# A change to a kernel

A Trainium2 kernel in Tile for eight cores. Each change is traced through the code before it is run; then its result is given, and at the end why.

## The inputs

From the reference program:

~~~python
kernel_name = 'mk_seq_preln_d1_jaxref_r4_206d28'
~~~

The reference program's inputs, by name, type and shape, before any split over the cores:

~~~text
L0_attn_x: bfloat16 [8, 1024, 256]
L0_attn_Wqkv: bfloat16 [256, 768]
L0_attn_Wo: bfloat16 [256, 256]
L0_attn_bo: bfloat16 [256]
L0_ffn_cn_w1: bfloat16 [256, 256]
L0_ffn_cn_b1: bfloat16 [256]
L0_ffn_cn_w2: bfloat16 [256, 128]
L0_ffn_cn_b2: bfloat16 [128]
L0_ffn_cn_w3: bfloat16 [128, 64]
L0_ffn_cn_b3: bfloat16 [64]
L0_ffn_cn_w4: bfloat16 [64, 1]
L0_ffn_cn_b4: bfloat16 [1]
L0_ffn_gc_w1: bfloat16 [256, 128]
L0_ffn_gc_b1: bfloat16 [128]
L0_ffn_gc_w2: bfloat16 [128, 64]
L0_ffn_gc_b2: bfloat16 [64]
L0_ffn_gc_w3: bfloat16 [64, 1]
L0_ffn_gc_b3: bfloat16 [1]
L0_ffn_adaptive_range: bfloat16 [1]
~~~

## The kernel

This version passes the check below.

~~~python
from contextlib import ExitStack
import ml_dtypes
import numpy as np
from concourse import bass, mybir
from concourse.libnrt import get_dma_mask_from_physical, logical_to_physical_core_id, PhysicalAddress
BF = mybir.dt.bfloat16
F32 = mybir.dt.float32
ACT = mybir.ActivationFunctionType
ALU = mybir.AluOpType
T, C, H, D = 1024, 256, 16, 16
G = 4
EPS = 1e-5
def input_shard_spec():
    return {"L0_attn_x": (("core_a", "core_b", "hbm"), None, None)}
def _constants():
    half = D // 2
    inv = 1.0 / 10000.0 ** (np.arange(half, dtype=np.float64) / half)
    ang = np.arange(T, dtype=np.float64)[None, :] * inv[:, None]
    cos = np.repeat(np.cos(ang), 2, axis=0)
    sin = np.repeat(np.sin(ang), 2, axis=0)
    sin[0::2] *= -1.0
    trig = np.tile(np.concatenate([cos, sin], axis=0), (4, 1))
    bf = ml_dtypes.bfloat16
    return trig.astype(bf), np.eye(128).astype(bf)
def kernel(tc, ins, outs):
    nc = tc.nc
    out = outs[0]
    trig_np, eye_np = _constants()
    trig_d = nc.inline_tensor(trig_np, name="c_trig")
    eye_d = nc.inline_tensor(eye_np, name="c_eye")
    I = {k.replace("L0_", ""): v for k, v in ins.items()}
    with (
        tc.sbuf_pool(name="const", bufs=1) as cp,
        tc.sbuf_pool(name="work", bufs=3) as wp,
        tc.psum_pool(name="ps", bufs=1) as pp,
        ExitStack() as stack,
    ):
        sp = stack.enter_context(tc.psum_pool(name="scores", bufs=3))
        nc.scalar.preload_act_table_set("natural_log_exp_and_others")
        xv = I["attn_x"][0].rearrange("(t p) c -> p t c", p=128)
        x = cp.tile([128, 8, C], BF, name="x")
        nc.sync.dma_start(out=x[:, 0:4, :], in_=xv[:, 0:4, :])
        wqkv = cp.tile([128, 2, 768], BF, name="wqkv")
        nc.scalar.dma_start(out=wqkv[:], in_=I["attn_Wqkv"][:, :].rearrange("(k p) n -> p k n", p=128))
        eye = cp.tile([128, 128], BF, name="eye")
        nc.sync.dma_start(out=eye[:], in_=eye_d[:, :])
        trig = cp.tile([128, T], BF, name="trig")
        nc.scalar.dma_start(out=trig[:], in_=trig_d[:, :])
        nc.sync.dma_start(out=x[:, 4:8, :], in_=xv[:, 4:8, :])
        def load(key, shape, view):
            t = cp.tile(shape, BF, name="w_" + key)
            nc.sync.dma_start(out=t[:], in_=view)
            return t
        wo = load("wo", [128, 2, C], I["attn_Wo"][:, :].rearrange("(k p) n -> p k n", p=128))
        w1 = load("w1", [128, 2, C], I["ffn_cn_w1"][:, :].rearrange("(k p) n -> p k n", p=128))
        w2 = load("w2", [128, 2, 128], I["ffn_cn_w2"][:, :].rearrange("(k p) n -> p k n", p=128))
        w3 = load("w3", [128, 64], I["ffn_cn_w3"][:, :])
        w4 = cp.tile([128, 2], BF, name="w4")
        nc.gpsimd.memset(w4[:], 0.0)
        b3 = cp.tile([128, 1], BF, name="b3")
        for j in range(2):
            nc.sync.dma_start(out=w4[64 * j : 64 * j + 64, j : j + 1], in_=I["ffn_cn_w4"][:, :])
            nc.sync.dma_start(
                out=b3[64 * j : 64 * j + 64, :], in_=I["ffn_cn_b3"][:].rearrange("(p o) -> p o", o=1)
            )
        b1 = load("b1", [128, 2], I["ffn_cn_b1"][:].rearrange("(k p) -> p k", p=128))
        b2 = load("b2", [128, 1], I["ffn_cn_b2"][:].rearrange("(p o) -> p o", o=1))
        b4 = load("b4", [128, 1], I["ffn_cn_b4"][:].partition_broadcast(128))
        g1 = load("g1", [128, 2, 128], I["ffn_gc_w1"][:, :].rearrange("(k p) n -> p k n", p=128))
        g2 = load("g2", [128, 64], I["ffn_gc_w2"][:, :])
        g3 = load("g3", [64, 1], I["ffn_gc_w3"][:, :])
        gb1 = load("gb1", [128, 1], I["ffn_gc_b1"][:].rearrange("(p o) -> p o", o=1))
        gb2 = load("gb2", [64, 1], I["ffn_gc_b2"][:].rearrange("(p o) -> p o", o=1))
        gb3 = load("gb3", [128, 1], I["ffn_gc_b3"][:].partition_broadcast(128))
        ar = load("ar", [128, 1], I["ffn_adaptive_range"][:].partition_broadcast(128))
        bo = load("bo", [128, C], I["attn_bo"][:].partition_broadcast(128))
        wq = cp.tile([128, 2, H, 32], BF, name="wq")
        wk = cp.tile([128, 2, H, 32], BF, name="wk")
        V = cp.tile([128, 8, H, 32], BF, name="V")
        xn = cp.tile([128, 8, C], BF, name="xn")
        xnT = cp.tile([128, 2, T], BF, name="xnT")
        Qa = cp.tile([128, G, T], BF, name="Qa")
        Ka = cp.tile([128, G, T], BF, name="Ka")
        Kr = cp.tile([128, G, T], BF, name="Kr")
        On = cp.tile([128, 8, C], BF, name="On")
        recs = cp.tile([128, 8, H], F32, name="recs")
        OT = cp.tile([128, 2, T], BF, name="OT")
        xb = cp.tile([128, 8, C], F32, name="xb")
        x1 = cp.tile([128, 8, C], F32, name="x1")
        x0 = cp.tile([128, 8, C], BF, name="x0")
        x0T = cp.tile([128, 2, T], BF, name="x0T")
        j0 = cp.tile([128, 8, C], BF, name="j0")
        n0 = cp.tile([128, 8, C], BF, name="n0")
        AB = cp.tile([128, 8, 2 * C], BF, name="AB")
        warm = cp.tile([128, 512], BF, name="warm")
        one = cp.tile([128, 1], BF, name="one")
        nc.gpsimd.memset(one[:], 1.0)
        ones = cp.tile([128, 1], BF, name="ones")
        nc.gpsimd.memset(ones[:], 1.0 / T)
        eps = cp.tile([128, 1], F32, name="eps")
        nc.gpsimd.memset(eps[:], EPS)
        tri = cp.tile([128, 2, 128], BF, name="tri")
        nc.gpsimd.memset(tri[:], 1.0)
        nc.gpsimd.affine_select(
            tri[:], tri[:], pattern=[[0, 2], [1, 128]], compare_op=ALU.is_ge, fill=0.0, base=0, channel_multiplier=-1
        )
        vcopy = nc.vector.tensor_copy
        def ln_stats(src, t0, n):
            mv = wp.tile([128, n, 2], F32, name="bnmv", bufs=3)
            for i in range(n):
                st = wp.tile([128, 6], F32, name="bnst", bufs=3)
                nc.vector.bn_stats(st[:], src[:, t0 + i, :])
                nc.vector.bn_aggr(mv[:, i, :], st[:])
            return mv
        def ln_apply(src, dst, t0, n, mv):
            r = wp.tile([128, n], F32, name="rstd", bufs=3)
            nc.scalar.activation(r[:], mv[:, :, 1], ACT.Ln, bias=eps[:])
            nc.scalar.activation(r[:], r[:], ACT.Exp, scale=-0.5)
            for i in range(n):
                nc.vector.tensor_scalar(
                    dst[:, t0 + i, :], src[:, t0 + i, :], mv[:, i, 0:1], r[:, i : i + 1], ALU.subtract, ALU.mult
                )
        misc_from = [(pp, "misc", 1)]
        I32 = mybir.dt.int32
        def ln_newton(src, dst, t0, n, mv, between={}):
            u = wp.tile([128, n], F32, name="nv", bufs=3)
            nc.vector.tensor_scalar(u[:], mv[:, :, 1], EPS, 0.5, ALU.add, ALU.mult)
            y = wp.tile([128, n], F32, name="ny", bufs=3)
            nc.vector.tensor_scalar(y[:].bitcast(I32), u[:].bitcast(I32), 1, None, ALU.logical_shift_right)
            nc.vector.tensor_scalar(y[:].bitcast(I32), y[:].bitcast(I32), -1, 0x5F3759DF - (1 << 22), ALU.mult, ALU.add)
            t = wp.tile([128, n], F32, name="nt", bufs=3)
            for it in range(2):
                nc.vector.tensor_tensor(t[:], y[:], y[:], ALU.mult)
                if it + 1 in between:
                    between[it + 1]()
                nc.vector.tensor_tensor(t[:], t[:], u[:], ALU.mult)
                nc.vector.scalar_tensor_tensor(y[:], t[:], 1.5, y[:], ALU.subtract, ALU.mult)
            for i in range(n):
                nc.vector.tensor_scalar(
                    dst[:, t0 + i, :], src[:, t0 + i, :], mv[:, i, 0:1], y[:, i : i + 1], ALU.subtract, ALU.mult
                )
        def misc(shape, dt, name):
            pool, tag, bufs = misc_from[0]
            return pool.tile(shape, dt, name=name, tag=tag, bufs=bufs)
        def transposes(src, dstT, t0, n, eng):
            ps = misc([128, 2, n, 128], BF, "tp")
            for i in range(n):
                for k in range(2):
                    nc.tensor.transpose(ps[:, k, i, :], src[:, t0 + i, k * 128 : (k + 1) * 128], eye[:])
            eng(dstT[:, :, t0 * 128 : (t0 + n) * 128], ps[:].rearrange("p k a b -> p k (a b)"))
        def project(w, dst, g, qt, ps):
            sl = slice(qt * 512, (qt + 1) * 512)
            for k in range(2):
                nc.tensor.matmul(
                    ps, w[:, k, 4 * g : 4 * g + 4, :].rearrange("p h d -> p (h d)"), xnT[:, k, sl],
                    start=(k == 0), stop=(k == 1),
                )
            nc.vector.tensor_tensor(dst[:, g, sl], ps, trig[:, sl], ALU.mult)
        swap = [i ^ 16 for i in range(32)]
        def rotate_k(g, c0, w):
            ks = wp.tile([128, 512], BF, name="ks", bufs=2)
            nc.vector.stream_shuffle(ks[:, 0:w], Ka[:, g, c0 : c0 + w], mask=swap)
            nc.vector.tensor_tensor(Kr[:, g, c0 : c0 + w], Ka[:, g, c0 : c0 + w], ks[:, 0:w], ALU.add)
        def project_k(g, qt, ps):
            project(wk, Ka, g, qt, ps)
            rotate_k(g, qt * 512, 512)
        def values(t, n, ps, eng):
            for j in range(n):
                for k in range(2):
                    nc.tensor.matmul(
                        ps[:, j, :], xnT[:, k, (t + j) * 128 : (t + j + 1) * 128], wqkv[:, k, 512:768],
                        start=(k == 0), stop=(k == 1),
                    )
            eng(V[:, t : t + n, :, 0:16], ps.rearrange("p j (h d) -> p j h d", d=16))
        def f_q(g, qt):
            return lambda: project(wq, Qa, g, qt, misc([128, 512], F32, "qp")[:])
        def f_k(g, qt):
            return lambda: project_k(g, qt, misc([128, 512], F32, "kp")[:])
        def f_v(t):
            return lambda: values(t, 2, misc([128, 2, C], F32, "vp")[:], vcopy)
        def units(qt):
            d = 4 * qt
            u = [[(kb, 0, 512, 0)] for kb in range(d)]
            return u + [[(d, 0, 512, 0)], [(d + 1, 128, 384, 0), (d + 3, 384, 128, 384)], [(d + 2, 256, 256, 0)]]
        order = [(0, 0), (1, 0), (0, 1), (1, 1), (2, 0), (3, 0), (2, 1), (3, 1)]
        steps = [(g, qt, u, i) for g, qt in order for i, u in enumerate(units(qt))]
        Ps, Os, osbs = {}, {}, {}
        def scores(s, pair):
            g, qt, unit, _ = steps[s]
            S = sp.tile([128, 2, 512], F32, name="S", tag="S", bufs=3)
            P = wp.tile([128, 2, 512], BF, name="P", bufs=8)
            Ps[s, pair] = P
            for kb, c0, w, off in unit:
                for j in range(2):
                    r = 32 * (2 * pair + j)
                    nc.tensor.matmul(
                        S[:, j, off : off + w],
                        Kr[r : r + 32, g, kb * 128 : (kb + 1) * 128],
                        Qa[r : r + 32, g, qt * 512 + c0 : qt * 512 + 512],
                        start=True, stop=True, skip_group_check=True,
                    )
            width = sum(u[2] for u in unit)
            nc.scalar.activation(P[:, :, 0:width], S[:, :, 0:width], ACT.Exp, scale=D**-0.5)
            for kb, c0, w, off in unit:
                if kb >= 4 * qt and s >= len(steps) - 2:
                    blk = P[:, :, off : off + 128]
                    nc.vector.tensor_tensor(blk, blk, tri[:], ALU.mult)
                elif kb >= 4 * qt:
                    blk = P[:, :, off : off + 128]
                    nc.gpsimd.affine_select(
                        blk, blk, pattern=[[0, 2], [1, 128]], compare_op=ALU.is_ge, fill=0.0,
                        base=0, channel_multiplier=-1,
                    )
        def weighted(s):
            g, qt, unit, i = steps[s]
            if i == 0:
                Os[g, qt] = pp.tile([128, 512], F32, name="O", tag="O", bufs=1)
            O = Os[g, qt]
            n = len(units(qt))
            for kb, c0, w, off in unit:
                for pair in range(2):
                    P = Ps[s, pair]
                    for j in range(2):
                        h = 2 * pair + j
                        nc.tensor.matmul(
                            O[32 * h : 32 * h + 32, c0:512], V[:, kb, 4 * g + h, :], P[:, j, off : off + w],
                            start=(i == 0), stop=(i == n - 1), skip_group_check=True,
                            tile_position=(0, 32 * h),
                        )
            return i == n - 1
        def normalize(g, t, osb, n):
            ps = misc([128, n, 4, 32], BF, "ot")
            for i in range(n):
                nc.tensor.transpose(
                    ps[:, i, :, :].rearrange("p h d -> p (h d)"), osb[:, i * 128 : (i + 1) * 128], eye[:]
                )
            rec = recs[:, t : t + n, 4 * g : 4 * g + 4].unsqueeze(3)
            nc.vector.reciprocal(rec, ps[:, :, :, 16:17])
            nc.vector.tensor_tensor(
                On[:, t : t + n, 64 * g : 64 * g + 64].rearrange("p t (h d) -> p t h d", d=16),
                ps[:, :, :, 0:16], rec.to_broadcast([128, n, 4, 16]), ALU.mult,
            )
        def flip(k, t, n, eng):
            ps = misc([128, n, 128], BF, "flip")
            for i in range(n):
                nc.tensor.transpose(ps[:, i, :], On[:, t + i, k * 128 : (k + 1) * 128], eye[:])
            eng(OT[:, k, t * 128 : (t + n) * 128], ps[:].rearrange("p a b -> p (a b)"))
        def finish_group(g, qt):
            osbs[g, qt] = wp.tile([128, 512], BF, name="osb", bufs=2)
            vcopy(osbs[g, qt][:], Os[g, qt][:])
        def out_proj(t, ks, dst):
            ps = misc([128, 2, C], F32, "yp")
            for j in range(2):
                for k in ks:
                    nc.tensor.matmul(
                        ps[:, j, :], OT[:, k, (t + j) * 128 : (t + j + 1) * 128], wo[:, k, :],
                        start=(k == ks[0]), stop=(k == ks[-1]),
                    )
            nc.vector.tensor_tensor(dst[:, t : t + 2, :], ps[:], xb[:, t : t + 2, :], ALU.add)
        def twist(t):
            q = [x0[:, t : t + 2, 64 * m : 64 * m + 64] for m in range(4)]
            z = [j0[:, t : t + 2, 64 * m : 64 * m + 64] for m in range(4)]
            nc.gpsimd.tensor_copy(z[0], q[2])
            nc.gpsimd.tensor_scalar(z[1], q[3], -1.0, None, ALU.mult)
            nc.gpsimd.tensor_scalar(z[2], q[0], -1.0, None, ALU.mult)
            nc.gpsimd.tensor_copy(z[3], q[1])
            nc.vector.tensor_scalar(n0[:, t : t + 2, :], x0[:, t : t + 2, :], -1.0, None, ALU.mult)
        def f_ab(t, eng):
            def go():
                ps = misc([128, 2 * C], F32, "abp")
                for k in range(2):
                    nc.tensor.matmul(
                        ps[:], x0T[:, k, t * 128 : (t + 1) * 128], wAB[:, k, :], start=(k == 0), stop=(k == 1)
                    )
                eng(AB[:, t, :], ps[:])
            return go
        gparts = [cp.tile([128, 2], F32, name=f"gs{i}") for i in range(2)]
        th0 = cp.tile([128, 4], F32, name="th0")
        def gsum(t0):
            ps = misc([128, 2], F32, "gm")
            for t in range(t0, t0 + 4):
                for k in range(2):
                    nc.tensor.matmul(
                        ps[:, k : k + 1], x0[:, t, k * 128 : (k + 1) * 128], ones[:],
                        start=(t == t0 and k == 0), stop=(t == t0 + 3), skip_group_check=True,
                    )
            nc.vector.tensor_copy(gparts[t0 // 4][:], ps[:])
        mvs = {}
        def first_half():
            def stats(t):
                out_proj(t, [0, 1], x1)
                mvs[t] = ln_stats(x1, t, 2)
            def apply(t):
                ln_apply(x1, x0, t, 2, mvs[t])
                twist(t)
            return stats, apply
        for dst, off, copy in ((wk, 256, nc.gpsimd.tensor_copy), (wq, 0, nc.gpsimd.tensor_copy)):
            src = wqkv[:, :, off : off + 256]
            for k in range(2):
                copy(dst[:, k, :, 0:16], src[:, k, :].rearrange("p (h d) -> p h d", d=16))
                s5 = src[:, k, :].rearrange("p (h i two) -> p h i two", i=8, two=2)
                d5 = dst[:, k, :, 16:32].rearrange("p h (i two) -> p h i two", two=2)
                copy(d5[:, :, :, 0], s5[:, :, :, 1])
                copy(d5[:, :, :, 1], s5[:, :, :, 0])
        nc.gpsimd.memset(V[:, :, :, 16:32], 1.0)
        def s_half():
            return sp.tile([128, 2, 512], F32, name="kq0", tag="S", bufs=3)[:, 0, :]
        def rstd(mv, n):
            r = wp.tile([128, n], F32, name="rstd", bufs=3)
            nc.scalar.activation(r[:], mv[:, :, 1], ACT.Ln, bias=eps[:])
            nc.scalar.activation(r[:], r[:], ACT.Exp, scale=-0.5)
            return r
        def shift(mv, r, n):
            nb = wp.tile([128, n], F32, name="nmean", bufs=3)
            nc.vector.scalar_tensor_tensor(nb[:], mv[:, :, 0], -1.0, r[:], ALU.mult, ALU.mult)
            return nb
        def apply_act(t, nb, r, i):
            nc.scalar.activation(
                xn[:, t, :], x[:, t, :], ACT.Identity, bias=nb[:, i : i + 1], scale=r[:, i : i + 1]
            )
        def apply_dve(t, mv, r, i):
            nc.vector.tensor_scalar(
                xn[:, t, :], x[:, t, :], mv[:, i, 0:1], r[:, i : i + 1], ALU.subtract, ALU.mult
            )
        def stats_into(mv, i, t):
            st = wp.tile([128, 6], F32, name="bnst", bufs=3)
            nc.vector.bn_stats(st[:], x[:, t, :])
            nc.vector.bn_aggr(mv[:, i, :], st[:])
        def flip_xn(t, n, dsts):
            for i in range(n):
                for k in range(2):
                    nc.tensor.transpose(dsts[k][:, i * 128 : (i + 1) * 128], xn[:, t + i, k * 128 : (k + 1) * 128], eye[:])
        def s_bf(name):
            return sp.tile([128, 2, 512], BF, name=name, tag="S", bufs=3)
        def start():
            nc.vector.memset(warm[:], 0.0)
            wps = misc([128, 512], F32, "warmp")
            for _ in range(11):
                nc.tensor.matmul(wps[:], warm[:, 0:128], warm[:], start=True, stop=True)
            mv = [wp.tile([128, 2, 2], F32, name=f"mv{i}", bufs=1) for i in range(4)]
            stats_into(mv[0], 0, 0)
            stats_into(mv[0], 1, 1)
            r0 = rstd(mv[0], 2)
            stats_into(mv[1], 0, 2)
            nb0 = shift(mv[0], r0, 2)
            stats_into(mv[1], 1, 3)
            apply_act(0, nb0, r0, 0)
            r1 = rstd(mv[1], 2)
            apply_act(1, nb0, r0, 1)
            for i in range(2):
                apply_dve(2 + i, mv[1], r1, i)
            ta, tb = misc([128, 512], BF, "tp0"), s_bf("tp1")[:, 0, :]
            flip_xn(0, 4, (ta, tb))
            stats_into(mv[2], 0, 4)
            nc.scalar.copy(xnT[:, 0, 0:512], ta[:])
            vcopy(xnT[:, 1, 0:512], tb)
            stats_into(mv[2], 1, 5)
            r2 = rstd(mv[2], 2)
            kp, qp = s_half(), s_half()
            for w, p in ((wk, kp), (wq, qp)):
                for k in range(2):
                    nc.tensor.matmul(
                        p, w[:, k, 0:4, :].rearrange("p h d -> p (h d)"), xnT[:, k, 0:512], start=(k == 0), stop=(k == 1)
                    )
            nc.vector.tensor_tensor(Ka[:, 0, 0:128], kp[:, 0:128], trig[:, 0:128], ALU.mult)
            rotate_k(0, 0, 128)
            nb2 = shift(mv[2], r2, 2)
            nc.vector.tensor_tensor(Qa[:, 0, 0:512], qp, trig[:, 0:512], ALU.mult)
            for i in range(2):
                apply_act(4 + i, nb2, r2, i)
            nc.vector.tensor_tensor(Ka[:, 0, 128:512], kp[:, 128:512], trig[:, 128:512], ALU.mult)
            scores(0, 0)
            scores(0, 1)
            rotate_k(0, 128, 384)
            project(wq, Qa, 1, 0, pp.tile([128, 512], F32, name="q10", tag="O", bufs=1)[:])
            project_k(1, 0, misc([128, 512], F32, "k10")[:])
            scores(1, 0)
            scores(1, 1)
            for i in range(2):
                stats_into(mv[3], i, 6 + i)
            scores(2, 0)
            values(0, 2, pp.tile([128, 2, C], F32, name="v0", tag="O", bufs=1)[:], vcopy)
            scores(2, 1)
            r3 = rstd(mv[3], 2)
            values(2, 2, misc([128, 2, C], F32, "v2")[:], vcopy)
            scores(3, 0)
            scores(3, 1)
            for i in range(2):
                apply_dve(6 + i, mv[3], r3, i)
        sgn = cp.tile([128, 1], F32, name="sgn")
        nc.gpsimd.memset(sgn[0:64, :], 1.0)
        nc.gpsimd.memset(sgn[64:128, :], -1.0)
        wAB = cp.tile([128, 2, 2 * C], BF, name="wAB")
        for k in range(2):
            nc.gpsimd.tensor_copy(wAB[:, k, 0:C], w1[:, k, :])
        nc.gpsimd.tensor_scalar(wAB[:, 0, C:], w1[:, 1, :], sgn[:], -1.0, ALU.mult, ALU.mult)
        nc.gpsimd.tensor_scalar(wAB[:, 1, C:], w1[:, 0, :], sgn[:], None, ALU.mult)
        g3r = cp.tile([64, 128], BF, name="g3r")
        nc.gpsimd.tensor_copy(g3r[:], g3[:].to_broadcast([64, 128]))
        b4h = cp.tile([128, 1], F32, name="b4h")
        nc.gpsimd.tensor_scalar(b4h[:], b4[:], 0.5, None, ALU.mult)
        gb3h = cp.tile([128, 1], F32, name="gb3h")
        nc.gpsimd.tensor_scalar(gb3h[:], gb3[:], 0.5, None, ALU.mult)
        c3 = cp.tile([128, 1], F32, name="c3")
        nc.gpsimd.tensor_scalar(c3[:], ar[:], 0.3, None, ALU.mult)
        c7 = cp.tile([128, 1], F32, name="c7")
        nc.gpsimd.tensor_scalar(c7[:], ar[:], 0.7, None, ALU.mult)
        mine = cp.tile([128, 8, C], BF, name="mine")
        cA = cp.tile([128, 1], F32, name="cA")
        def global_net():
            gm = wp.tile([128, 2], BF, name="gmean")
            nc.vector.tensor_tensor(gm[:], gparts[0][:], gparts[1][:], ALU.add)
            yield "PE", 0.05, 0.0
            ps = misc([128, 1], F32, "gh1")
            for k in range(2):
                nc.tensor.matmul(ps[:], g1[:, k, :], gm[:, k : k + 1], start=(k == 0), stop=(k == 1))
            yield "ACT", 0.15, 0.0
            gh1 = wp.tile([128, 1], BF, name="gh1s")
            nc.scalar.activation(gh1[:], ps[:], ACT.Gelu, bias=gb1[:])
            yield "PE", 0.03, 0.0
            ps = misc([64, 1], F32, "gh2")
            nc.tensor.matmul(ps[:], g2[:], gh1[:], start=True, stop=True)
            yield "ACT", 0.15, 0.0
            gh2 = wp.tile([64, 1], BF, name="gh2s")
            nc.scalar.activation(gh2[:], ps[:], ACT.Gelu, bias=gb2[:])
            yield "PE", 0.03, 0.0
            ps = misc([128, 1], F32, "gh3")
            nc.tensor.matmul(ps[:], g3r[:], gh2[:], start=True, stop=True)
            yield "ACT", 0.15, 0.0
            thg = wp.tile([128, 1], F32, name="thg")
            nc.scalar.activation(thg[:], ps[:], ACT.Tanh, bias=gb3h[:], scale=0.5)
            yield "DVE", 0.15, 0.0
            nc.vector.tensor_scalar(cA[:], thg[:], c7[:], 0.1, ALU.mult, ALU.add)
        chunks = [(0, 2), (2, 2), (4, 2), (6, 2), (0, 4)]
        def net(c, cyc):
            t0, n = chunks[c]
            w, half = 128 * n, 64 * n
            h1 = wp.tile([128, 2, 512], BF, name="h1", bufs=4)
            p1 = 0.19 * n
            yield "PE", 2 * p1, 0.16 * n if cyc else 0.0
            h1p = []
            for m in range(2):
                ps = fp.tile([128, 512], F32, name="h1p", tag="f", bufs=6)
                h1p.append(ps)
                if cyc == 0:
                    for k in range(2):
                        nc.tensor.matmul(
                            ps[:, 0:w], w1[:, k, m * 128 : (m + 1) * 128], x0T[:, k, t0 * 128 : t0 * 128 + w],
                            start=(k == 0), stop=(k == 1),
                        )
                else:
                    for i in range(n):
                        for q, d in enumerate(state[c, "diag"][i]):
                            nc.tensor.matmul(
                                ps[:, i * 128 : (i + 1) * 128],
                                AB[:, t0 + i, q * C + m * 128 : q * C + (m + 1) * 128], d,
                                start=(q == 0), stop=(q == 1), skip_group_check=True,
                            )
            yield "ACT", 0.3 + 0.22 * n, p1
            for m in range(2):
                nc.scalar.activation(h1[:, m, 0:w], h1p[m][:, 0:w], ACT.Gelu, bias=b1[:, m : m + 1])
            yield "PE", 0.19 * n, 0.09 * n
            ps = fp.tile([128, 512], F32, name="h2p", tag="f", bufs=6)
            for k in range(2):
                nc.tensor.matmul(ps[:, 0:w], w2[:, k, :], h1[:, k, 0:w], start=(k == 0), stop=(k == 1))
            yield "ACT", 0.15 + 0.11 * n, 0.0
            h2 = wp.tile([128, 512], BF, name="h2", bufs=4)
            nc.scalar.activation(h2[:, 0:w], ps[:, 0:w], ACT.Gelu, bias=b2[:])
            yield "PE", 0.1 * n, 0.0
            ps = fp.tile([128, 260], F32, name="h3p", tag="f", bufs=6)
            for j in range(2):
                nc.tensor.matmul(
                    ps[64 * j : 64 * j + 64, 0:half], w3[:], h2[:, j * half : (j + 1) * half], start=True, stop=True,
                    skip_group_check=True, tile_position=(0, 64 * j),
                )
            yield "ACT", 0.15 + 0.055 * n, 0.0
            h3 = wp.tile([128, 256], BF, name="h3", bufs=4)
            nc.scalar.activation(h3[:, 0:half], ps[:, 0:half], ACT.Gelu, bias=b3[:])
            yield "PE", 0.05, 0.0
            for i in range(n // 2):
                nc.tensor.matmul(
                    ps[:, 256 + i : 256 + n : n // 2], h3[:, i * 128 : (i + 1) * 128], w4[:], start=True, stop=True,
                    skip_group_check=True,
                )
            yield "ACT", 0.15, 0.0
            th = th0 if c == 4 else wp.tile([128, n], F32, name=f"th{n}", bufs=4)
            nc.scalar.activation(th[:], ps[:, 256 : 256 + n], ACT.Tanh, bias=b4h[:], scale=0.5)
            state[c, "th"] = th[:]
        def update(c, cyc):
            t0, n = chunks[c]
            def small(name):
                return wp.tile([128, n], F32, name=f"{name}{n}", bufs=4)
            cn = small("cn")
            nc.vector.tensor_scalar(cn[:], state[c, "th"], c3[:], cA[:], ALU.mult, ALU.add)
            if cyc == 2:
                for i in range(n):
                    base, js = state[c, "pre"][i]
                    nc.vector.scalar_tensor_tensor(
                        mine[:, t0 + i, :], js, cn[:, i : i + 1], base, ALU.mult, ALU.add
                    )
                return
            if cyc == 0:
                state[c, "c1"] = cn
                vs = (None, cn)
            else:
                c1 = state[c, "c1"]
                a, b, t = small("a"), small("b"), small("t")
                nc.vector.tensor_tensor(t[:], cn[:], c1[:], ALU.mult)
                nc.vector.tensor_tensor(b[:], cn[:], c1[:], ALU.add)
                nc.vector.tensor_scalar(a[:], t[:], -1.0, 1.0, ALU.mult, ALU.add)
                vs = state[c, "ab"] = (a, b)
            ds = []
            for i in range(n):
                dd = []
                for v in vs:
                    if v is None:
                        dd.append(eye[:])
                        continue
                    d = wp.tile([128, 128], BF, name="diag", bufs=16)
                    nc.vector.tensor_scalar(d[:], eye[:], v[:, i : i + 1], None, ALU.mult)
                    dd.append(d[:])
                ds.append(dd)
            state[c, "diag"] = ds
        def prefinal(c):
            t0, n = chunks[c]
            state[c, "pre"] = []
            for i in range(0, n, 2):
                yield "PE", 0.75, 0.0
                js = pp.tile([128, 2, C], F32, name="js", tag=("O", "misc")[c % 2], bufs=1)
                s2 = fp.tile([128, 2, C], F32, name="s2", tag="f", bufs=6)
                for dst, u, v in ((s2, x0, j0), (js, j0, n0)):
                    if dst is js:
                        yield "PE", 0.75, 0.2
                    for j in range(2):
                        da, db = state[c, "diag"][i + j]
                        nc.tensor.matmul(
                            dst[:, j, :], da, u[:, t0 + i + j, :], start=True, stop=False, skip_group_check=True
                        )
                        nc.tensor.matmul(
                            dst[:, j, :], db, v[:, t0 + i + j, :], start=False, stop=True, skip_group_check=True
                        )
                yield "DVE", 0.6, 0.9
                base = wp.tile([128, 2, C], F32, name="base", bufs=4)
                nc.vector.tensor_tensor(base[:], s2[:], x1[:, t0 + i : t0 + i + 2, :], ALU.add)
                state[c, "pre"] += [(base[:, j, :], js[:, j, :]) for j in range(2)]
        bad = cp.tile([1, 1], mybir.dt.int32, name="bad")
        DEN_MIN, DEN_MAX = 1e-20, 1e25
        low = cp.tile([128, 8 * H], F32, name="low")
        good = cp.tile([128, 8 * H], BF, name="good")
        def check_ranges():
            r = recs[:].rearrange("p t h -> p (t h)")
            return (
                lambda: nc.vector.tensor_scalar(low[:], r, 1.0 / DEN_MIN, None, ALU.is_le),
                lambda: nc.vector.scalar_tensor_tensor(good[:], r, 1.0 / DEN_MAX, low[:], ALU.is_ge, ALU.mult),
            )
        def count_bad():
            ps = misc([1, 8 * H], F32, "goods")
            nc.tensor.matmul(ps[:], one[:], good[:], start=True, stop=True)
            total = wp.tile([1, 1], F32, name="total", bufs=1)
            nc.vector.reduce_sum(total[:], ps[:], axis=mybir.AxisListType.X)
            nc.vector.tensor_scalar(bad[:], total[:], -1.0, float(128 * 8 * H), ALU.mult, ALU.add)
        def exact_softmax():
            span = 896 + T
            spare = AB[:].rearrange("p t c -> p (t c)")
            after = spare[:, 2048 : 2048 + span]
            before = j0[:].rearrange("p t c -> p (t c)")[:, 0:span]
            for m, base, step, cm in ((after, 896, -1, 1), (before, -896, 1, -1)):
                nc.gpsimd.memset(m, 0.0)
                nc.gpsimd.affine_select(
                    m, m, pattern=[[step, span]], compare_op=ALU.is_ge, fill=-1e30, base=base, channel_multiplier=cm
                )
            zero = wp.tile([128, 128], BF, name="zero", bufs=1)
            nc.gpsimd.memset(zero[:], 0.0)
            pick = spare[:, 0:2048].rearrange("p (h m) -> p h m", h=H)
            vcopy(pick, eye[:, 0:H].unsqueeze(2).to_broadcast([128, H, 128]))
            maxT = n0[:].rearrange("p t c -> p (t c)")[:, 0:T]
            rows = wp.tile([128, 4], F32, name="rows", bufs=1)
            nc.gpsimd.memset(rows[:], 0.0)
            for j in range(4):
                nc.gpsimd.memset(rows[32 * j : 32 * j + 32, j : j + 1], 1.0)
            ds = bass.ds
            with tc.For_i(0, 8, hint_engines=()) as t:
                top = wp.tile([128, 2, H], F32, name="top", bufs=2)
                with tc.For_i(0, G, hint_engines=()) as g:
                    for j in range(4):
                        qz = wp.tile([128, 128], BF, name="qz", bufs=4)
                        nc.vector.tensor_scalar(
                            qz[:], Qa[:, ds(g, 1), ds(t * 128, 128)].squeeze(1), rows[:, j : j + 1], None, ALU.mult
                        )
                        for half in range(2):
                            hs = slice(half * 512, half * 512 + 512)
                            ps = misc([128, 512], F32, "rowmax")
                            nc.tensor.matmul(ps[:], qz[:], Kr[:, ds(g, 1), hs].squeeze(1), start=True, stop=True)
                            nc.vector.tensor_tensor(
                                ps[:], ps[:], after[:, ds(896 + half * 512 - t * 128, 512)], ALU.add
                            )
                            nc.vector.reduce_max(
                                top[:, half : half + 1, ds(4 * g + j, 1)].squeeze(1), ps[:], axis=mybir.AxisListType.X
                            )
                neg = wp.tile([128, 128], BF, name="neg", bufs=2)
                nc.vector.memset(neg[:], 0.0)
                nc.vector.tensor_tensor(top[:, 0, :], top[:, 0, :], top[:, 1, :], ALU.max)
                nc.vector.tensor_scalar(neg[:, 0:H], top[:, 0, :], -1.0, None, ALU.mult)
                ps = misc([128, 128], BF, "maxp")
                nc.tensor.transpose(ps[:], neg[:], eye[:])
                vcopy(maxT[:, ds(t * 128, 128)], ps[:])
            O = [pp.tile([128, 512], F32, name="Ox", tag=tag, bufs=1) for tag in ("O", "misc")]
            with tc.For_i(0, G, hint_engines=()) as g:
                for qt in range(2):
                    nc.tensor.matmul(
                        O[qt][:], zero[:], trig[:, 0:512], start=True, stop=False, skip_group_check=True
                    )
                with tc.For_i(0, 8, hint_engines=()) as kb:
                    vb = wp.tile([128, 4, 32], BF, name="vb", bufs=2)
                    vcopy(vb[:], V[:, ds(kb, 1), ds(4 * g, 4), :].squeeze(1))
                    kz = wp.tile([128, 4, 128], BF, name="kz", bufs=2)
                    for j in range(4):
                        nc.vector.tensor_scalar(
                            kz[:, j, :], Kr[:, ds(g, 1), ds(kb * 128, 128)].squeeze(1), rows[:, j : j + 1], None, ALU.mult
                        )
                    for qt in range(2):
                        qs = slice(qt * 512, qt * 512 + 512)
                        for h in range(4):
                            r = 32 * h
                            ps = misc([128, 512], F32, "Sx")
                            nc.tensor.matmul(
                                ps[:], kz[:, h, :], Qa[:, ds(g, 1), qs].squeeze(1),
                                start=True, stop=False, skip_group_check=True,
                            )
                            nc.tensor.matmul(
                                ps[:], pick[:, ds(4 * g + h, 1), :].squeeze(1), maxT[:, qs], start=False, stop=True,
                                skip_group_check=True,
                            )
                            nc.vector.tensor_tensor(
                                ps[:], ps[:], before[:, ds(896 + qt * 512 - kb * 128, 512)], ALU.add
                            )
                            P = wp.tile([128, 512], BF, name="Px", bufs=4)
                            nc.scalar.activation(P[:], ps[:], ACT.Exp, scale=D**-0.5)
                            nc.tensor.matmul(
                                O[qt][r : r + 32, :], vb[:, h, :], P[:],
                                start=False, stop=False, skip_group_check=True, tile_position=(0, r),
                            )
                for qt in range(2):
                    osb = wp.tile([128, 512], BF, name="osb", bufs=2)
                    vcopy(osb[:], O[qt][:])
                    ps = misc([128, 4, 4, 32], BF, "ot")
                    for i in range(4):
                        nc.tensor.transpose(
                            ps[:, i, :, :].rearrange("p h d -> p (h d)"), osb[:, i * 128 : (i + 1) * 128], eye[:]
                        )
                    rec = wp.tile([128, 4, 4, 1], F32, name="recx", bufs=2)
                    nc.vector.reciprocal(rec[:], ps[:, :, :, 16:17])
                    nc.vector.tensor_tensor(
                        On[:, 4 * qt : 4 * qt + 4, ds(64 * g, 64)].rearrange("p t (h d) -> p t h d", d=16),
                        ps[:, :, :, 0:16], rec[:].to_broadcast([128, 4, 4, 16]), ALU.mult,
                    )
            for t in range(8):
                nc.vector.tensor_tensor(xb[:, t, :], x[:, t, :], bo[:], ALU.add)
            sums = wp.tile([128, 8, 2], F32, name="sums", bufs=1)
            with tc.For_i(0, 8, hint_engines=()) as t:
                on = wp.tile([128, C], BF, name="onx", bufs=1)
                vcopy(on[:], On[:, ds(t, 1), :].squeeze(1))
                ot = wp.tile([128, 2, 128], BF, name="otx", bufs=1)
                ps = misc([128, 2, 128], BF, "flip")
                for k in range(2):
                    nc.tensor.transpose(ps[:, k, :], on[:, k * 128 : (k + 1) * 128], eye[:])
                vcopy(ot[:], ps[:])
                ps = misc([128, C], F32, "yp")
                for k in range(2):
                    nc.tensor.matmul(ps[:], ot[:, k, :], wo[:, k, :], start=(k == 0), stop=(k == 1))
                xx = wp.tile([128, 1, C], F32, name="xx", bufs=1)
                nc.vector.tensor_tensor(xx[:], ps[:].unsqueeze(1), xb[:, ds(t, 1), :], ALU.add)
                vcopy(x1[:, ds(t, 1), :], xx[:])
                xt = wp.tile([128, 1, C], BF, name="xt", bufs=1)
                ln_newton(xx, xt, 0, 1, ln_stats(xx, 0, 1))
                vcopy(x0[:, ds(t, 1), :], xt[:])
                ps = misc([128, 2, 128], BF, "tp")
                gm = misc([128, 2], F32, "gm")
                for k in range(2):
                    xk = xt[:, 0, k * 128 : (k + 1) * 128]
                    nc.tensor.transpose(ps[:, k, :], xk, eye[:])
                    nc.tensor.matmul(gm[:, k : k + 1], xk, ones[:], start=True, stop=True, skip_group_check=True)
                vcopy(x0T[:, :, ds(t * 128, 128)], ps[:])
                vcopy(sums[:, ds(t, 1), :].squeeze(1), gm[:])
            for j in range(2):
                nc.vector.reduce_sum(
                    gparts[j][:], sums[:, 4 * j : 4 * j + 4, :].rearrange("p t k -> p k t"), axis=mybir.AxisListType.X
                )
            for t in (0, 2, 4, 6):
                twist(t)
            with tc.For_i(0, 4, hint_engines=()) as t:
                ps = misc([128, 2 * C], F32, "abp")
                for k in range(2):
                    nc.tensor.matmul(
                        ps[:], x0T[:, k, ds(t * 128, 128)], wAB[:, k, :], start=(k == 0), stop=(k == 1)
                    )
                vcopy(AB[:, ds(t, 1), :].squeeze(1), ps[:])
            for _ in net(4, 0):
                pass
        post_stats, post_apply = first_half()
        def f_norm(g, qt):
            return lambda: normalize(g, 4 * qt, osbs[g, qt], 4)
        def f_flip(k, qt):
            return lambda: flip(k, 4 * qt, 4, vcopy)
        def f_part(t):
            return lambda: out_proj(t, [0], xb)
        def f_stats(t):
            return lambda: post_stats(t)
        def f_apply(t):
            return lambda: post_apply(t)
        plan = {
            2: [lambda: transposes(xn, xnT, 4, 4, vcopy)], 3: [f_q(0, 1)], 4: [f_norm(0, 0)], 5: [f_k(0, 1)], 6: [f_v(4)],
            7: [f_norm(1, 0)], 8: [f_v(6)], 9: [f_q(1, 1)], 10: [f_q(2, 0)], 11: [f_k(1, 1)], 12: [f_q(3, 0)],
            14: [f_norm(0, 1)], 15: [f_k(2, 0)], 16: [f_k(3, 0)], 17: [f_k(2, 1)], 18: [f_flip(0, 0)], 19: [f_q(2, 1)],
            21: [f_norm(1, 1)], 22: [f_q(3, 1)],
            23: [f_flip(0, 1)], 24: [f_norm(2, 0)], 25: [f_part(4)], 26: [f_part(6)], 27: [f_norm(3, 0)],
            28: [f_k(3, 1)], 29: [f_flip(1, 0)], 30: [f_stats(0)], 31: [f_stats(2)], 32: [f_apply(0), f_apply(2)],
            34: [f_norm(2, 1)], 35: [lambda: transposes(x0, x0T, 0, 4, vcopy)], 36: [lambda: gsum(0)],
        }
        N = len(steps)
        ET = mybir.EngineType
        sent = [(0, 2), (2, 2), (4, 2), (6, 2)]
        every = [cp.tile([128, 8, n, C], BF, name=f"every{k}") for k, (_, n) in enumerate(sent)]
        comm = ExitStack()
        cc = comm.enter_context(
            tc.collective(replica_groups=[list(range(8))], shared_outs=[e[:] for e in every], sems=4)
        )
        with tc.manual_schedule(engines={ET.PE, ET.Activation, ET.DVE, ET.Pool}):
            start()
            for s in range(N + 1):
                if 3 < s + 1 < N:
                    scores(s + 1, 0)
                    scores(s + 1, 1)
                if s >= 1:
                    g, qt, unit, _ = steps[s - 1]
                    if weighted(s - 1) and (g, qt) != (G - 1, 1):
                        finish_group(g, qt)
                if 16 <= s < 24:
                    t = s - 16
                    nc.gpsimd.tensor_tensor(xb[:, t, :], x[:, t, :], bo[:], ALU.add)
                for f in plan.get(s, ()):
                    f()
            stack.close()
            fp = stack.enter_context(tc.psum_pool(name="ffn", bufs=6, reuse_waits="tile"))
            misc_from[0] = (fp, "f", 6)
            nc.scalar.preload_act_table_set("gelu_and_others")
            state = {}
            thread = net(4, 0)
            for _ in range(3):
                next(thread)
            g, qt = G - 1, 1
            osb = wp.tile([128, 512], BF, name="osb", bufs=2)
            for c0 in (0, 256):
                vcopy(osb[:, c0 : c0 + 256], Os[g, qt][:, c0 : c0 + 256])
            for t in (4, 6):
                normalize(g, t, osb[:, (t - 4) * 128 : (t - 2) * 128], 2)
            for t in (4, 6):
                flip(1, t, 2, vcopy)
            for t in (4, 6):
                ps = misc([128, 2, C], F32, "yp")
                for j in range(2):
                    nc.tensor.matmul(
                        ps[:, j, :], OT[:, 1, (t + j) * 128 : (t + j + 1) * 128], wo[:, 1, :], start=True, stop=True
                    )
                for j in range(2):
                    nc.vector.tensor_tensor(x1[:, t + j, :], ps[:, j, :], xb[:, t + j, :], ALU.add)
            for _ in range(4):
                next(thread)
            mv = ln_stats(x1, 4, 4)
            marks = check_ranges()
            ln_newton(x1, x0, 4, 4, mv, dict(zip((1, 2), marks)))
            for _ in thread:
                pass
            for t in range(4):
                f_ab(t, nc.scalar.copy)()
            count_bad()
            gsum(4)
            for t in (4, 6):
                transposes(x0, x0T, t, 2, nc.scalar.copy)
        for t in (4, 6):
            twist(t)
        with tc.If(nc.values_load(bad[0:1, 0:1], min_val=0, max_val=128 * 8 * H) != 0):
            exact_softmax()
        HOP = 0.2
        threads, free = {}, {"PE": 0.0, "ACT": 0.0, "DVE": 0.0}
        def spawn(name, gen, at, bias):
            part = next(gen, None)
            if part:
                threads[name] = [at, gen, part, bias]
        def drain(name):
            if name in threads:
                for _ in threads.pop(name)[1]:
                    pass
        def f_abs(c):
            t0, n = chunks[c]
            for t in range(t0, t0 + n):
                yield "PE", 0.5, 0.0
                ps = misc([128, 2 * C], F32, "abp")
                for k in range(2):
                    nc.tensor.matmul(
                        ps[:], x0T[:, k, t * 128 : (t + 1) * 128], wAB[:, k, :], start=(k == 0), stop=(k == 1)
                    )
                yield "DVE", 0.6, 0.0
                vcopy(AB[:, t, :], ps[:])
        now = [0.0]
        def life(c, first):
            n = chunks[c][1]
            for cyc in range(first, 3):
                if cyc == 1:
                    drain(("ab", c))
                for k, part in enumerate(net(c, cyc)):
                    if k == 1 and cyc == 0:
                        spawn(("ab", c), f_abs(c), now[0], 0.1)
                    if k == (2 if c < 2 else 4) and cyc == 2:
                        spawn(("pre", c), prefinal(c), now[0], 0.3)
                    yield part
                yield "DVE", 0.3 + (0.35 + 0.33 * n if cyc == 1 else 0.163 * n if cyc == 0 else 0.4 * n), 0.0
                if cyc == 2:
                    drain(("pre", c))
                update(c, cyc)
        def common():
            yield from global_net()
            spawn(1, first_half_life(1), now[0], 0.15)
            yield from first_half_life(0)
        def first_half_life(c):
            state[c, "th"] = th0[:, 2 * c : 2 * c + 2]
            yield "DVE", 0.65, 0.0
            update(c, 0)
            yield from life(c, 1)
        with tc.manual_schedule(engines={ET.PE, ET.Activation, ET.DVE}):
            spawn(0, common(), 0.0, 0.0)
            spawn(2, life(2, 0), 0.0, 0.3)
            spawn(3, life(3, 0), 0.0, 0.4)
            while threads:
                def start_of(name):
                    at, _, (engine, _, lead), bias = threads[name]
                    return max(at + HOP - lead, free[engine])
                name = min(threads, key=lambda k: start_of(k) + threads[k][3])
                at, gen, (engine, cost, lead), bias = threads[name]
                begin = start_of(name)
                end = max(begin + cost, at + HOP + 0.1)
                free[engine] = begin + cost
                now[0] = end
                part = next(gen, None)
                if part is None:
                    threads.pop(name, None)
                else:
                    threads[name][0], threads[name][2] = end, part
        def route(arm, rank):
            first = arm.logical - arm.logical % 8
            node = arm.node_id_4 & 1
            src = logical_to_physical_core_id(first + rank, node, trn_type="TRN2")
            dst = logical_to_physical_core_id(first, node, trn_type="TRN2")
            return PhysicalAddress.from_phys(dst), get_dma_mask_from_physical(src, dst)
        for arm in tc.SwitchCoreId([ET.Pool, ET.SP], n=512):
            rank = arm.logical % 8
            pa, mask = route(arm, rank)
            for k, (t0, n) in enumerate(sent):
                cc.remote_dma(
                    every[k][:, rank, :, :], mine[:, t0 : t0 + n, :], remote_sem=cc.sems[k], pid=pa.pnc,
                    routing_id=pa.rid, dma_engine_mask=mask,
                )
            if rank == 0:
                total = sum(bin(route(arm, r)[1]).count("1") for r in range(8))
                for k, (t0, n) in enumerate(sent):
                    nc.sync.dma_start(
                        out=out[0].rearrange("(t p) c -> p t c", p=128)[:, t0 : t0 + n, :], in_=mine[:, t0 : t0 + n, :]
                    )
                    cc.wait_inc(cc.sems[k], total, acquire=[every[k][:]])
                    for r in range(1, 8):
                        nc.sync.dma_start(
                            out=out[r].rearrange("(t p) c -> p t c", p=128)[:, t0 : t0 + n, :],
                            in_=every[k][:, r, :, :],
                        )
        comm.close()
~~~

## The check

Each version is built for the chip and then run in the instruction-level simulator with its race detector on. The run must end, and the outputs must be finite and agree with the reference within bounds. A version can fail by a data race, a semaphore race, a deadlock, NaN or inf, wrong values, a read of memory that it has not written, or a refusal by the build. The simulator fills memory that was never written with NaN and refuses most reads of bytes that still belong to an earlier tile. Tile gives a tile its slot at its first write; tiles of one tag take their slots in the order in which the code first writes them, while other ready work may be reordered; a deadlock over slots is found when the kernel is built. The race detector takes semaphore waits and drains, with what follows from them, as order. Queue order serves between TensorE's matmuls and transposes, except in the row-tile case below; on another engine it does not order a compute instruction's write after an earlier compute instruction's read, whatever the distance. It also counts as data races, when nothing orders them, two engines on one PSUM bank and 32-partition quadrant, reads included; two matmuls from different row tiles of one tiling mode into one bank and quadrant; and two Pool instructions in which different Q7 cores both read or both write the same 16 partitions, the cores being counted from each operand's start partition. A wait on an engine's compute instruction covers its earlier compute instructions. Most reads of SBUF or PSUM bytes last written under another tensor's name are refused, padding included.

## Change 1, to the kernel above

~~~diff
--- before.py
+++ after.py
@@ -92,7 +92,7 @@
         j0 = cp.tile([128, 8, C], BF, name="j0")
         n0 = cp.tile([128, 8, C], BF, name="n0")
         AB = cp.tile([128, 8, 2 * C], BF, name="AB")
-        warm = cp.tile([128, 512], BF, name="warm")
+        warm = AB[:, 0, :]
         one = cp.tile([128, 1], BF, name="one")
         nc.gpsimd.memset(one[:], 1.0)
         ones = cp.tile([128, 1], BF, name="ones")
@@ -333,10 +333,10 @@
         def s_bf(name):
             return sp.tile([128, 2, 512], BF, name=name, tag="S", bufs=3)
         def start():
-            nc.vector.memset(warm[:], 0.0)
+            nc.vector.memset(warm, 0.0)
             wps = misc([128, 512], F32, "warmp")
             for _ in range(11):
-                nc.tensor.matmul(wps[:], warm[:, 0:128], warm[:], start=True, stop=True)
+                nc.tensor.matmul(wps[:], warm[:, 0:128], warm, start=True, stop=True)
             mv = [wp.tile([128, 2, 2], F32, name=f"mv{i}", bufs=1) for i in range(4)]
             stats_into(mv[0], 0, 0)
             stats_into(mv[0], 1, 1)
@@ -431,7 +431,7 @@
             nc.scalar.activation(thg[:], ps[:], ACT.Tanh, bias=gb3h[:], scale=0.5)
             yield "DVE", 0.15, 0.0
             nc.vector.tensor_scalar(cA[:], thg[:], c7[:], 0.1, ALU.mult, ALU.add)
-        chunks = [(0, 2), (2, 2), (4, 2), (6, 2), (0, 4)]
+        chunks = [(0, 2), (2, 2), (4, 2), (6, 2), (0, 4), (4, 4)]
         def net(c, cyc):
             t0, n = chunks[c]
             w, half = 128 * n, 64 * n
@@ -483,13 +483,13 @@
                     skip_group_check=True,
                 )
             yield "ACT", 0.15, 0.0
-            th = th0 if c == 4 else wp.tile([128, n], F32, name=f"th{n}", bufs=4)
+            th = th0 if c == 4 else wp.tile([128, n], F32, name=f"th{n}", bufs=8)
             nc.scalar.activation(th[:], ps[:, 256 : 256 + n], ACT.Tanh, bias=b4h[:], scale=0.5)
             state[c, "th"] = th[:]
         def update(c, cyc):
             t0, n = chunks[c]
             def small(name):
-                return wp.tile([128, n], F32, name=f"{name}{n}", bufs=4)
+                return wp.tile([128, n], F32, name=f"{name}{n}", bufs=8)
             cn = small("cn")
             nc.vector.tensor_scalar(cn[:], state[c, "th"], c3[:], cA[:], ALU.mult, ALU.add)
             if cyc == 2:
@@ -516,7 +516,7 @@
                     if v is None:
                         dd.append(eye[:])
                         continue
-                    d = wp.tile([128, 128], BF, name="diag", bufs=16)
+                    d = wp.tile([128, 128], BF, name="diag", bufs=24)
                     nc.vector.tensor_scalar(d[:], eye[:], v[:, i : i + 1], None, ALU.mult)
                     dd.append(d[:])
                 ds.append(dd)
@@ -540,7 +540,7 @@
                             dst[:, j, :], db, v[:, t0 + i + j, :], start=False, stop=True, skip_group_check=True
                         )
                 yield "DVE", 0.6, 0.9
-                base = wp.tile([128, 2, C], F32, name="base", bufs=4)
+                base = wp.tile([128, 2, C], F32, name="base", bufs=3)
                 nc.vector.tensor_tensor(base[:], s2[:], x1[:, t0 + i : t0 + i + 2, :], ALU.add)
                 state[c, "pre"] += [(base[:, j, :], js[:, j, :]) for j in range(2)]
         bad = cp.tile([1, 1], mybir.dt.int32, name="bad")
@@ -809,8 +809,6 @@
                 if cyc == 1:
                     drain(("ab", c))
                 for k, part in enumerate(net(c, cyc)):
-                    if k == 1 and cyc == 0:
-                        spawn(("ab", c), f_abs(c), now[0], 0.1)
                     if k == (2 if c < 2 else 4) and cyc == 2:
                         spawn(("pre", c), prefinal(c), now[0], 0.3)
                     yield part
@@ -820,17 +818,27 @@
                 update(c, cyc)
         def common():
             yield from global_net()
-            spawn(1, first_half_life(1), now[0], 0.15)
-            yield from first_half_life(0)
-        def first_half_life(c):
-            state[c, "th"] = th0[:, 2 * c : 2 * c + 2]
+            threads.pop("global", None)
+            spawn(1, half_life(1), now[0], 0.3)
+            spawn(0, half_life(0), now[0], 0.1)
+        def pair():
+            for k, part in enumerate(net(5, 0)):
+                if k == 1:
+                    for c in (2, 3):
+                        spawn(("ab", c), f_abs(c), now[0], 0.1)
+                yield part
+            spawn(3, half_life(3), now[0], 0.1)
+            threads.pop(2, None)
+            spawn(2, half_life(2), now[0], 0.0)
+        def half_life(c):
+            drain("global")
+            state[c, "th"] = (th0 if c < 2 else state[5, "th"])[:, 2 * (c % 2) : 2 * (c % 2) + 2]
             yield "DVE", 0.65, 0.0
             update(c, 0)
             yield from life(c, 1)
         with tc.manual_schedule(engines={ET.PE, ET.Activation, ET.DVE}):
-            spawn(0, common(), 0.0, 0.0)
-            spawn(2, life(2, 0), 0.0, 0.3)
-            spawn(3, life(3, 0), 0.0, 0.4)
+            spawn("global", common(), 0.0, 0.0)
+            spawn(2, pair(), 0.0, 0)
             while threads:
                 def start_of(name):
                     at, _, (engine, _, lead), bias = threads[name]
~~~

### Trace

1. The hunks in order:
- `warm` becomes `AB[:, 0, :]` (1024 B per partition of a const tile); the memset and 11 warm matmuls use it.
- `chunks` gains index 5 = (4, 4).
- `th{n}` and the `small` tags go from 4 to 8 bufs.
- `diag` goes from 16 to 24 bufs.
- `base` goes from 4 to 3 bufs.
- `life` no longer spawns `f_abs`.
- `common` pops "global" and spawns 1 and 0; new `pair` runs `net(5, 0)`, spawns the `f_abs` of chunks 2 and 3, then threads 3 and 2; `half_life` replaces `first_half_life`.
- The initial spawns become "global" and 2.

2. `warm`. Does any other name touch these bytes, or does a read precede the write? `nc.vector.memset(warm, 0.0)` writes all 512 columns under the name AB, and the warm matmuls read exactly those. The next writer of AB[:, 0, :] is `f_ab(0, nc.scalar.copy)` in the first schedule, a ScalarE write after a TensorE read. Both are accesses of one tile, so Tile derives that semaphore. The write waits on `abp` matmuls queued after the warm ones in any case. Closed.

3. Space. The old `warm` frees 512 * 2 = 1024 B. `diag` adds 8 * 256 = 2048 B and `base` drops 2 * 256 * 4 = 2048 B. `cn2`, `a2`, `b2`, `t2` and `th2` each gain four buffers of 8 B, and `th4` is new with eight of 16 B. Even at 32 B a buffer that is 5 * 128 + 256 = 896 B. The sum does not grow past the old one.

4. Shapes of `net(5, 0)`. t0 = 4, n = 4, so w = 512 and half = 256. `x0T[:, k, 512:1024]` is in range and is written by the two `transposes(x0, x0T, t, 2, nc.scalar.copy)`. `h1p[:, 0:512]` fills one 2 KiB bank. In `h3p`, 64 rows by 256 columns go to each half and the w4 outputs go to columns 256 to 259 with step 2: legal, the same arithmetic as chunk 4. `th` is `[128, 4]` named `th4`, and `state[5, "th"]` is sliced `[0:2]` for chunk 2 and `[2:4]` for chunk 3. Column order: for j = 0, 1 the w4 matmul of block i writes columns 256+i and 256+i+2, so columns 0 to 3 follow the tokens. Closed.

5. Is `cA` written before `update(c, 0)` reads it? `half_life` begins with `drain("global")`, which exhausts `common` if it still lives. If `common` is live, its `global_net` finishes in code before the `state[c, "th"]` line, and its tail pops a missing key harmlessly. If `common` has ended, `cA` is already written. Chunks 0 and 1 are spawned after `yield from global_net()`. Closed.

6. The thread table, run by hand. `spawn` does `threads[name] = [at, gen, part, bias]` after one `next`. At the start the keys are "global" and 2, where key 2 holds `pair()` at its first PE yield.
- First trip for name = 2: `part = next(gen, None)` issues the h1 matmuls and returns the ACT yield, k = 1. Before that yield, `("ab", 2)` and `("ab", 3)` are spawned. The loop stores the new end and part.
- Middle trips: ACT, PE, ACT and so on up to k = 7, the last ACT yield of `net`.
- Last trip: `name` is 2 and `next(gen, None)` resumes `pair`. The Tanh is issued, `net` ends and the for loop ends. `spawn(3, half_life(3), ...)` adds key 3. `threads.pop(2, None)` removes the `pair` entry. `spawn(2, half_life(2), ...)` sets `threads[2]` to the new generator, standing at its DVE yield before `update(2, 0)`. Then `pair` returns, so `next` gives None.

7. What does the main loop do with that None? The line is `if part is None: threads.pop(name, None)` with name still 2. The key now holds `half_life(2)`, so the pop removes the live new thread. Is there a guard by generator identity? The loop has none. Does anything spawn 2 again? Only the initial `spawn(2, pair(), 0.0, 0)` and this one do. So `half_life(2)` is lost at its first yield. `update(2, 0)`, `life(2, 1)`, `prefinal(2)` and `update(2, 2)` never run.

8. Does the same hit the others? `common` runs under "global" and spawns 1 and 0, so the closing pop of "global" finds nothing. `half_life(3)` sits under key 3 and survives. `("ab", 2)` stays a thread of its own, runs to its end and only writes AB[:, 4:6]. Only chunk 2 is dropped.

9. Consequence. `mine` is written only by `mine[:, t0 + i, :]` in `update` with cyc == 2. Chunks 0, 1 and 3 cover t = 0 to 3 and 6, 7. t = 4 and 5 are never written, in either arm of the `If`: `exact_softmax` does not touch `mine`. Afterwards `cc.remote_dma(every[2][:, rank, :, :], mine[:, 4:6, :], ...)` reads those bytes on every core, and rank 0 also stores them by `nc.sync.dma_start` to `out[0]`. The tile has its slot from the other chunks' writes, but these 2 * 256 * 2 = 1024 B per partition hold the fill for never-written memory.

10. Could the build stop earlier on slots? `base` with 3 bufs now serves only chunks 0, 1 and 3, so none waits. The `js` tag "O" serves chunk 0 alone. Tag "misc" serves 1 and 3: the later of their two `js` waits for the `mine` update of the other chunk. By the cost figures `global_net` ends near 2 µs and `net(5, 0)` near 6, so chunk 1 leads by roughly 4 µs and its last matmuls should precede chunk 3's `js` on TensorE. Tag "f": a net holds at most two unread tiles, and its ACT part reads both before the next PE write. Three nets hold six, and an `abp` or `s2` may be a seventh whose wait falls on ACT or DVE readers of matmuls already issued. No certain cycle shows, though the exact interleaving was only estimated.

11. Weighing. The lost thread is certain on any interleaving, since it follows from the key 2 being reused inside the generator it holds. The first visible effect should be the DMA's read of never-written `mine[:, 4:6, :]`, ahead of any comparison of values; NaN in the output would be the same fault seen later. A slot deadlock at build is a small residual. The forecast is failure by a read of unwritten memory.

Verdict before the run: it reads memory that it has not written, or goes out of bounds (chance of passing: 3 in 100).

### Result

The version read memory that it had not written, or went out of bounds.

~~~text
concourse.bass_interp.WorkerFailure: Worker process crashed during simulation: 2 (exit code 1)
Worker 2 raised RuntimeError: Attempt to read data for sbuf tensor mine_214 (id: 59) accessed memory that's uninitialized
~~~

## Trying a fix

Step 7 found this fault: the loop's closing `threads.pop(name, None)` drops `half_life(2)`. Worker 2's uninitialized `mine_214` (id 59) is the tile `mine`, whose t = 4 and 5 stay unwritten, as step 9 says. `pair` needs a key of its own.

~~~diff
--- before.py
+++ after.py
@@ -829,5 +829,4 @@
                 yield part
             spawn(3, half_life(3), now[0], 0.1)
-            threads.pop(2, None)
             spawn(2, half_life(2), now[0], 0.0)
         def half_life(c):
@@ -839,5 +838,5 @@
         with tc.manual_schedule(engines={ET.PE, ET.Activation, ET.DVE}):
             spawn("global", common(), 0.0, 0.0)
-            spawn(2, pair(), 0.0, 0)
+            spawn("pair", pair(), 0.0, 0)
             while threads:
                 def start_of(name):
~~~

With `pair` under its own key, the closing pop leaves key 2 alone and all eight t of `mine` are written. No space is added. The new risk is a slot cycle: chunks 0 and 2 share the one `O` buffer for `js`, and four chunks share three `base` buffers. Run by hand, the cost table puts `update(2, 2)` before chunk 0's `js` by about half a unit, so a pass is likely. Chance of passing: 77 in 100.

The patched version passed the check.

The run confirms that chunk 2's thread now survives and that the whole of `mine` is written before it is sent; the patched version was not run on a chip. The patch cures the fault and gives up no overlap and no part of the change. The removed `threads.pop(2, None)` was not tested alone. The loop's own `threads.pop(name, None)` is another place to mend. The pass shows no slot deadlock, but not the forecast's half-unit margin.

## Why change 1 failed

The rule comes from the code: the scheduling loop removes a finished thread by its key, not by its generator, so a generator must not put a new thread under the key that it still runs under. In the original kernel no generator respawned its own key, so the same pop line removed only the finished one.

A chip would be harmed too (not run): the missing instructions leave whatever SBUF held in the 128-row blocks t = 4 and 5 (rows 512 to 767) of every `out[r]`.

The trace in hindsight. Steps 7 and 9 decided it, and both hold. Three statements in step 10 depend on the lost thread and are right for the failing version only: "`base` with 3 bufs now serves only chunks 0, 1 and 3, so none waits", that the `js` tag "O" serves chunk 0 alone, and the count of three nets on tag "f". In the patched version four chunks use `base`, so the fourth needs a slot that an earlier one has released, chunks 0 and 2 share "O", and four nets can be live. Step 10's timing rested on cost estimates, and "near 2 µs" is false even by them: `global_net` waits behind the 1.52 µs h1 part of `net(5, 0)` on PE and behind its ACT parts, so the loop's own arithmetic ends it between 4 and 5 µs. The lead of "roughly 4 µs" shrinks to little more than 1 when the threads are spawned, and "near 6" holds. Even that lead is then lost: both first updates wait for DVE, and with bias 0.1 against 0.3 the loop issues `update(3, 0)` before `update(1, 0)`, so "chunk 1 leads" is false by the same arithmetic. The verdict rested on none of these. The first result settles the slot doubt for the failing version, whose build finished, and the pass settles it for the patched version with all four chunks.

To carry over. When a generator respawns its own key in a hand-written thread table, check whether the loop's cleanup after exhaustion removes by key or by generator, and follow which output slices then lose their only writer.
